# A change to a kernel

A Trainium2 kernel in Tile. Each change is traced through the code before it is run; then its result is given, and at the end why.

## The inputs

From the reference program:

~~~python
kernel_name = 'mk_seq_postln_d1_jaxref_r8_310f0e'
~~~

The reference program's inputs, by name, type and shape:

~~~text
L0_attn_x: float32 [16, 512, 128]
L0_attn_Wq: float32 [128, 128]
L0_attn_Wk: float32 [128, 128]
L0_attn_Wv: float32 [128, 128]
L0_attn_Wo: float32 [128, 128]
L0_attn_G1: float32 [128, 8]
L0_attn_G2: float32 [8, 128]
L0_attn_gamma: float32 [128]
L0_attn_beta: float32 [128]
L0_attn_theta: float32 [16, 1, 8]
L0_ffn_router_w: float32 [8, 128]
L0_ffn_rg: float32 [8, 128, 512]
L0_ffn_ru: float32 [8, 128, 512]
L0_ffn_rd: float32 [8, 512, 128]
L0_ffn_sg: float32 [128, 1024]
L0_ffn_su: float32 [128, 1024]
L0_ffn_sd: float32 [1024, 128]
~~~

## The kernel

This version passes the check below. Lines that stand in the diff are not repeated here, as marked.

~~~python
import math
from contextlib import ExitStack
import concourse.bass as bass
import concourse.tile as tile
from concourse import mybir
from concourse.bass import ds, ts
from concourse.masks import make_identity
from concourse._compat import with_exitstack
F32 = mybir.dt.float32
I32 = mybir.dt.int32
AF = mybir.ActivationFunctionType
ALU = mybir.AluOpType
AX = mybir.AxisListType
PSUM = bass.MemoryType.PSUM
DRAM = bass.MemoryType.DRAM
ORDERED = {mybir.EngineType.PE, mybir.EngineType.Activation, mybir.EngineType.DVE, mybir.EngineType.Pool}
P = 128
B, N, D = 16, 512, 128
NC = N // P
T = B * N
NT = T // P
E, CAP, IR, IS = 8, 1280, 512, 1024
NS = CAP // P
NSLOT = E * CAP
LN_EPS = 1e-5
RMS_EPS = 2.0 ** -23
FLT_MIN = 2.0 ** -126
C1 = 6.28125
C2 = 2029.0 / 2 ** 20
C3 = 2.0 * math.pi - C1 - C2
MAGIC = 1.5 * 2.0 ** 23
PI_BELOW = 3.141592
@with_exitstack
def tile_kernel(
    ctx: ExitStack,
    tc: tile.TileContext,
    x: bass.AP,
    xt: bass.AP,
    wqkv: bass.AP,
    wo: bass.AP,
    g1t: bass.AP,
    g2: bass.AP,
    gamma: bass.AP,
    beta: bass.AP,
    theta: bass.AP,
    router_t: bass.AP,
    rg: bass.AP,
    ru: bass.AP,
    rd: bass.AP,
    sg: bass.AP,
    su: bass.AP,
    sd: bass.AP,
    out: bass.AP,
):
    nc = tc.nc
    outv = out.rearrange("(t p) d -> p t d", p=P)
# ... lines 57 to 63 stand in the diff
    ident = keep.tile([P, P], F32, name="ident")
    make_identity(nc, ident)
    neghalf = keep.tile([P, NT], F32, name="neghalf")
    nc.gpsimd.memset(neghalf, -0.5)
    x1 = keep.tile([P, NT, D], F32, name="x1")
    x1T = keep.tile([P, T], F32, name="x1T")
    base = x1T.rearrange("p (t d) -> p t d", d=D)
    ms = keep.tile([P, NT], F32, name="ms")
    logits = keep.tile([P, NT, E], F32, name="logits")
    wts = keep.tile([P, 2, NT], F32, name="wts")
    idx = keep.tile([P, 2, NT], I32, name="idx")
    sg_sb = keep.tile([P, IS], F32, name="sg_sb")
    su_sb = keep.tile([P, IS], F32, name="su_sb")
    sd_sb = keep.tile([P, IS // P, D], F32, name="sd_sb")
    def ln_stats(src, mv, n):
        st = small.tile([P, n, 6], F32, tag="st", name="st")
        for c in range(n):
            nc.vector.bn_stats(st[:, c, :], src[:, c, :])
        for c in range(n):
            nc.vector.bn_aggr(mv[:, c, :], st[:, c, :])
    def rstd_of(var, n, eps):
        ve = small.tile([P, n], F32, tag="ve", name="ve")
        nc.vector.tensor_scalar(ve, var, eps, None, ALU.add)
        r = small.tile([P, n], F32, tag="rstd", name="rstd")
        nc.gpsimd.tensor_tensor(r, ve, neghalf[:, :n], ALU.pow)
# ... lines 89 to 99 stand in the diff
            sl = sp.tile([P, N], F32, tag="sl", name=f"sl_{b}_{i}")
            nc.scalar.activation(sl, pg, AF.Silu)
            h["s", i] = sl
        def up_half(i):
# ... lines 104 to 119 stand in the diff
                nc.vector.tensor_tensor(base[:, t, :], pd, x1[:, t, :], ALU.add)
        for i in range(IS // P):
            up.append(lambda i=i: gate_half(i))
            up.append(lambda i=i: up_half(i))
        for c in range(NC):
            for k in range(2):
                down.append(lambda c=c, k=k: down_half(c, k))
        return up, down
    down_of = {}
    def shared_order(seqs, psum):
        steps, behind = [], []
        for b in seqs:
            up, down = shared_steps(b, psum)
            down_of[b] = down
            steps += [(b, f) for f in up[:4]] + behind + [(b, f) for f in up[4:]]
# ... lines 135 to 148 stand in the diff
        xs, xts = {}, {}
# ... lines 150 to 164 stand in the diff
        nc.scalar.dma_start(wo_sb, wo)
        rw_sb = cst.tile([P, E], F32, name="rw_sb")
        nc.scalar.dma_start(rw_sb, router_t)
        gam = cst.tile([P, D], F32, name="gam")
        nc.scalar.dma_start(gam, gamma.partition_broadcast(P))
# ... lines 170 to 176 stand in the diff
        cst_tok = cst.tile([P, NC, 2, 16, 2, 8], F32, name="cst_tok")
# ... lines 178 to 211 stand in the diff
        )
        bmask = cst.tile([P, 64], F32, name="bmask")
        nc.gpsimd.memset(bmask, 1.0)
        nc.gpsimd.affine_select(
            bmask, bmask, pattern=[[-16, 8], [0, 8]], compare_op=ALU.is_ge, fill=0.0, base=0, channel_multiplier=1
        )
        nc.gpsimd.affine_select(
            bmask, bmask, pattern=[[16, 8], [0, 8]], compare_op=ALU.is_ge, fill=0.0, base=15, channel_multiplier=-1
        )
        rowi = cst.tile([P, 1], I32, name="rowi")
        nc.gpsimd.iota(rowi, pattern=[[0, 1]], base=0, channel_multiplier=1)
        nc.vector.tensor_scalar(rowi, rowi, 16, None, ALU.bitwise_and)
        bitf = cst.tile([P, 1], F32, name="bitf")
        nc.vector.tensor_copy(bitf, rowi)
        par = cst.tile([P, 2], F32, name="par")
        nc.vector.tensor_scalar(par[:, 0:1], bitf, -1.0 / 16, 1.0, ALU.mult, ALU.add)
        nc.vector.tensor_scalar(par[:, 1:2], bitf, 1.0 / 16, None, ALU.mult)
        expi = cst.tile([P, E], I32, name="expi")
        nc.gpsimd.iota(expi, pattern=[[1, E]], base=0, channel_multiplier=0)
        expf = cst.tile([P, E], F32, name="expf")
        nc.vector.tensor_copy(expf, expi)
        first = cst.tile([P, E], F32, name="first")
        nc.vector.tensor_scalar(first, expf, -1.0, float(E), ALU.mult, ALU.add)
        startrow = cst.tile([P, E], F32, name="startrow")
# ... lines 236 to 250 stand in the diff
            pq = ps_w.tile([P, 4, D], F32, tag="w", name=f"pq_{t}")
            nc.tensor.matmul(
                pq.rearrange("p a d -> p (a d)"), xts[b][:, ts(c, P)], W.rearrange("p a d -> p (a d)"),
                start=True, stop=True,
            )
            qk = wk2.tile([P, 2 * D], F32, tag="qk", name=f"qk_{t}")
            nc.scalar.activation(qk, pq[:, 0:2, :].rearrange("p a d -> p (a d)"), AF.Silu)
            if c == 0:
                gates[b] = wk2.tile([P, NC, D], F32, tag="gate", name=f"gate_{b}")
            nc.scalar.activation(gates[b][:, c, :], pq[:, 3, :], AF.Tanh, scale=0.5)
# ... lines 261 to 267 stand in the diff
                cst_tok[:, c].rearrange("p a h s d -> p (a h) s d"),
                ALU.mult,
            )
        def turn_over(t):
            hat = hats[t]
            pt = ps_w.tile([P, 2, 2, P], F32, tag="w", name=f"pt_{t}")
# ... lines 274 to 345 stand in the diff
            po = ps_w.tile([P, NC, D], F32, tag="w", name=f"po_{b}")
            for c in range(NC):
                nc.tensor.matmul(po[:, c, :], oT[:, ts(c, P)], wo_sb, start=True, stop=True)
            o = wk1.tile([P, NC, D], F32, tag="o", name=f"o_{b}")
            nc.vector.scalar_tensor_tensor(o, gate, 1.0, po, ALU.add, ALU.mult)
            nc.gpsimd.tensor_tensor(x_sb, x_sb, bet.unsqueeze(1).to_broadcast([P, NC, D]), ALU.add)
            yield
            mv = small.tile([P, NC, 2], F32, tag="mv", name="mv")
            ln_stats(o, mv, NC)
            r = rstd_of(mv[:, :, 1], NC, LN_EPS)
            yield
            w = wk1.tile([P, NC, D], F32, tag="w", name=f"w_{b}")
            for c in range(NC):
                nc.vector.scalar_tensor_tensor(
                    w[:, c, :], o[:, c, :], mv[:, c, 0:1], gam, ALU.subtract, ALU.mult
                )
            for c in range(NC):
                nc.vector.scalar_tensor_tensor(
                    w[:, c, :], w[:, c, :], r[:, c : c + 1], x_sb[:, c, :], ALU.mult, ALU.add
                )
            mv2 = small.tile([P, NC, 2], F32, tag="mv2", name="mv2")
            ln_stats(w, mv2, NC)
            r2 = rstd_of(mv2[:, :, 1], NC, LN_EPS)
            yield
            nb = small.tile([P, NC], F32, tag="nb", name="nb")
            nc.vector.scalar_tensor_tensor(nb, mv2[:, :, 0], -1.0, r2, ALU.mult, ALU.mult)
            nc.vector.tensor_tensor(ms[:, mine], r2, r2, ALU.mult)
            nc.vector.tensor_tensor(ms[:, mine], ms[:, mine], mv2[:, :, 1], ALU.mult)
            for c in range(NC):
                nc.scalar.activation(
                    x1[:, b * NC + c, :], w[:, c, :], AF.Identity, bias=nb[:, c : c + 1], scale=r2[:, c : c + 1]
                )
            yield
            px1 = ps_w.tile([P, N], F32, tag="w", name=f"px1_{b}")
            for c in range(NC):
                nc.tensor.transpose(px1[:, ts(c, P)], x1[:, b * NC + c, :], ident)
            nc.scalar.copy(x1T[:, ts(b, N)], px1)
            yield
            plg = ps_w.tile([P, NC, E], F32, tag="w", name=f"plg_{b}")
            for c in range(NC):
                nc.tensor.matmul(plg[:, c, :], x1T[:, ds(b * N + c * P, P)], rw_sb, start=True, stop=True)
            nc.vector.tensor_copy(logits[:, mine, :], plg)
        def route(b0, b1):
            t0, n = b0 * NC, (b1 - b0) * NC
            mine = slice(t0, t0 + n)
            def wide(name):
                return rp.tile([P, n, E], F32, tag=name, name=f"{name}_{b0}")
            def narrow(name):
                return rp.tile([P, n], F32, tag=name, name=f"{name}_{b0}")
            def by_token(t):
                return t.unsqueeze(2).to_broadcast([P, n, E])
            def by_expert(t):
# ... lines 398 to 437 stand in the diff
            self_ = sel.rearrange("p t e -> p (t e)")
# ... lines 439 to 465 stand in the diff
                out=xg_dram[:, :],
                out_offset=bass.IndirectOffsetOnAxis(ap=idx[:, k, t : t + 1], axis=0),
                in_=x1[:, t, :],
                in_offset=None,
                bounds_check=NSLOT - 1,
                oob_is_err=False,
            )
            tc.declare_no_dep(i.ins, group="scatter", reason="rows of different slots")
            tc.add_to_no_dep_group("scatter", i.ins)
        scatters = []
        def psum_a(kind):
            return ps_w, "w"
        feed = shared_order(range(NA), psum_a)
        ready = {}
        turns, todo = [], []
        def advance(gens):
# ... lines 482 to 536 stand in the diff
            rg_sb = wp.tile([P, IR], F32, tag="rg", name=f"rg_{e}")
            nc.sync.dma_start(rg_sb, rg[e])
            ru_sb = wp.tile([P, IR], F32, tag="ru", name=f"ru_{e}")
            nc.sync.dma_start(ru_sb, ru[e])
            rd_sb = wp.tile([P, IR // P, D], F32, tag="rd", name=f"rd_{e}")
            nc.sync.dma_start(rd_sb, rd[e].rearrange("(c p) d -> p c d", p=P))
            xg = wp.tile([P, NS, D], F32, tag="xg", name=f"xg_{e}")
# ... lines 544 to 550 stand in the diff
            return rg_sb, ru_sb, rd_sb, xgT
        ready = rows_of(0)
        for e in range(E):
            rg_sb, ru_sb, rd_sb, xgT = ready
            y = ep.tile([P, NS, D], F32, tag="y", name=f"y_{e}")
            for o0, n in parts:
                h = ep.tile([P, IR // P, N], F32, tag="eh", name=f"eh_{e}_{o0}")
                for i in range(IR // P):
                    pg = ps_g.tile([P, N], F32, tag="g", name=f"peg_{e}_{o0}_{i}")
                    nc.tensor.matmul(pg[:, :n], rg_sb[:, ts(i, P)], xgT[:, ds(o0, n)], start=True, stop=True)
                    pu = ps_g.tile([P, N], F32, tag="u", name=f"peu_{e}_{o0}_{i}")
                    nc.tensor.matmul(pu[:, :n], ru_sb[:, ts(i, P)], xgT[:, ds(o0, n)], start=True, stop=True)
                    sl = esp.tile([P, N], F32, tag="sl", name=f"esl_{e}_{o0}_{i}")
                    nc.scalar.activation(sl[:, :n], pg[:, :n], AF.Silu)
                    nc.vector.tensor_tensor(h[:, i, :n], sl[:, :n], pu[:, :n], ALU.mult)
                if o0 == parts[-1][0] and e + 1 < E:
                    ready = rows_of(e + 1)
                pd = ps_d.tile([P, NC, D], F32, tag="d", name=f"ped_{e}_{o0}")
                for c in range(n // P):
                    for i in range(IR // P):
                        nc.tensor.matmul(
                            pd[:, c, :], h[:, i, ts(c, P)], rd_sb[:, i, :],
                            start=(i == 0), stop=(i == IR // P - 1),
                        )
                nc.scalar.copy(y[:, o0 // P : (o0 + n) // P, :], pd[:, : n // P, :])
            nc.scalar.dma_start(y_dram[ts(e, CAP), :].rearrange("(c p) d -> p c d", p=P), y)
        pairs, stats, outs = {}, {}, {}
        def gather(t):
            pairs[t] = ys = gp.tile([P, 2, D], F32, tag="y", name=f"y_{t}")
            for k in range(2):
                nc.gpsimd.indirect_dma_start(
                    out=ys[:, k, :],
                    out_offset=None,
                    in_=y_dram[:, :],
                    in_offset=bass.IndirectOffsetOnAxis(ap=idx[:, k, t : t + 1], axis=0),
                    bounds_check=NSLOT,
                    oob_is_err=False,
                )
        def add_up(t):
            ys = pairs.pop(t)
            for k in range(2):
                nc.vector.scalar_tensor_tensor(
                    base[:, t, :], ys[:, k, :], wts[:, k, t : t + 1], base[:, t, :], ALU.mult, ALU.add
                )
            lot = lot_of[t]
            if t == lot[0]:
                stats[lot] = small.tile([P, NC, 2], F32, tag="mv", name="mv")
            ln_stats(base[:, t : t + 1, :], stats[lot][:, t - lot[0] : t - lot[0] + 1, :], 1)
        def root(lot):
            n = lot[1] - lot[0]
            outs[lot] = rstd_of(stats[lot][:, :n, 1], n, LN_EPS)
        def put_out(lot):
            n = lot[1] - lot[0]
            mv, rs = stats.pop(lot), outs.pop(lot)
            nb = small.tile([P, n], F32, tag="nb", name="nb")
            nc.vector.scalar_tensor_tensor(nb, mv[:, :n, 0], -1.0, rs, ALU.mult, ALU.mult)
            res = fp.tile([P, n, D], F32, tag="res", name=f"res_{lot[0]}")
            for c in range(n):
# ... lines 609 to 615 stand in the diff
            return (ps_d, "d") if kind == "d" else (ps_g, kind)
        with tc.manual_schedule(engines=ORDERED):
            steps = shared_order(range(NA, B), psum_c)
            downs = {b: 0 for b in range(NA, B)}
            LAG = 8
# ... lines 621 to 627 stand in the diff
                    if f in down_of[b]:
                        downs[b] += 1
                if g < NT and s >= 3 * g:
                    gather(g)
                    at[g] = s
                    g += 1
                if a < NT and a in at and s >= at[a] + LAG and (
                    a // NC < NA or downs[a // NC] >= 2 * (a % NC) + 2
                ):
                    add_up(a)
                    lot = lot_of[a]
# ... lines 639 to 650 stand in the diff
    import concourse.bacc as _bacc
    import concourse.tile as _tile
    from concourse import mybir as _mybir
    from concourse.bass_utils import run_bass_kernel_spmd as _run
    a = {k.removeprefix("L0_").removeprefix("attn_").removeprefix("ffn_"): _np.asarray(v) for k, v in inputs.items()}
    arrays = {
        "x": a["x"],
        "xt": a["x"].transpose(0, 2, 1),
        "wqkv": _np.concatenate([a["Wq"], a["Wk"], a["Wv"]], axis=1),
        "wo": a["Wo"],
        "g1t": a["G1"].T,
        "g2": a["G2"],
        "gamma": a["gamma"],
        "beta": a["beta"],
        "theta": a["theta"].reshape(128),
        "router_t": a["router_w"].T,
        "rg": a["rg"],
        "ru": a["ru"],
        "rd": a["rd"],
        "sg": a["sg"],
        "su": a["su"],
        "sd": a["sd"],
    }
    arrays = {k: _np.ascontiguousarray(v) for k, v in arrays.items()}
    nc = _bacc.Bacc("TRN2", target_bir_lowering=False, num_devices=1)
    args = [
        nc.dram_tensor(k, v.shape, _mybir.dt.from_np(v.dtype), kind="ExternalInput").ap()
        for k, v in arrays.items()
    ]
    o = nc.dram_tensor("o", (T, D), _mybir.dt.float32, kind="ExternalOutput").ap()
    with _tile.TileContext(nc) as tc:
        tile_kernel(tc, *args, o)
    r = _run(nc, [arrays], core_ids=[0])
    return r.results[0]["o"].reshape(B, N, D)
~~~

## The check

Each version is built for the chip and then run in the instruction-level simulator with its race detector on. The run must end, and the outputs must be finite and agree with the reference within bounds. A version can fail by a data race, a semaphore race, a deadlock, NaN or inf, wrong values, a read of memory that it has not written, or a refusal by the build. The simulator fills memory that was never written with NaN and refuses most reads of bytes that still belong to an earlier tile. Tile gives a tile its slot at its first write; tiles of one tag take their slots in the order in which the code first writes them, while other ready work may be reordered; a deadlock over slots is found when the kernel is built. The race detector takes semaphore waits and drains, with what follows from them, as order. Queue order serves between TensorE's matmuls and transposes, except in the row-tile case below; on another engine it does not order a compute instruction's write after an earlier compute instruction's read, whatever the distance. It also counts as data races, when nothing orders them, two engines on one PSUM bank and 32-partition quadrant, reads included; two matmuls from different row tiles of one tiling mode into one bank and quadrant; and two Pool instructions in which different Q7 cores both read or both write the same 16 partitions, the cores being counted from each operand's start partition. A wait on an engine's compute instruction covers its earlier compute instructions. Most reads of SBUF or PSUM bytes last written under another tensor's name are refused, padding included.

## Change 1, to the kernel above

~~~diff
--- before.py
+++ after.py
@@ -57,7 +57,7 @@
     keep = ctx.enter_context(tc.tile_pool(name="keep", bufs=1))
     dram = ctx.enter_context(tc.tile_pool(name="dram", bufs=1, space=DRAM))
     small = ctx.enter_context(tc.tile_pool(name="small", bufs=4))
-    hp = ctx.enter_context(tc.tile_pool(name="hid", bufs=2))
+    hp = ctx.enter_context(tc.tile_pool(name="hid", bufs=3))
     sp = ctx.enter_context(tc.tile_pool(name="sil", bufs=2))
     xg_dram = dram.tile([NSLOT, D], F32, name="xg_dram")
     y_dram = dram.tile([NSLOT + P, D], F32, name="y_dram")
@@ -89,11 +89,12 @@
         return r
     def shared_steps(b, psum):
         h = {}
+        half = IS // P // 2
         up, down = [], []
         seq = x1T[:, ts(b, N)]
         def gate_half(i):
-            if i == 0:
-                h[0] = hp.tile([P, IS // P, N], F32, tag="h", name=f"h_{b}")
+            if i % half == 0:
+                h[i // half] = hp.tile([P, half, N], F32, tag="h", name=f"h_{b}_{i}")
             pool, tag = psum("g")
             pg = pool.tile([P, N], F32, tag=tag, name=f"pg_{b}_{i}")
             nc.tensor.matmul(pg, sg_sb[:, ts(i, P)], seq, start=True, stop=True)
@@ -104,16 +105,15 @@
             pool, tag = psum("u")
             pu = pool.tile([P, N], F32, tag=tag, name=f"pu_{b}_{i}")
             nc.tensor.matmul(pu, su_sb[:, ts(i, P)], seq, start=True, stop=True)
-            nc.vector.tensor_tensor(h[0][:, i, :], h.pop(("s", i)), pu, ALU.mult)
+            nc.vector.tensor_tensor(h[i // half][:, i % half, :], h.pop(("s", i)), pu, ALU.mult)
         def down_half(c, k):
             if k == 0:
                 pool, tag = psum("d")
                 h["d"] = pool.tile([P, D], F32, tag=tag, name=f"pd_{b}_{c}")
             pd = h["d"]
-            n = IS // P // 2
-            for i in range(k * n, k * n + n):
+            for i in range(k * half, k * half + half):
                 nc.tensor.matmul(
-                    pd, h[0][:, i, ts(c, P)], sd_sb[:, i, :], start=(i == 0), stop=(i == IS // P - 1)
+                    pd, h[k][:, i - k * half, ts(c, P)], sd_sb[:, i, :], start=(i == 0), stop=(i == IS // P - 1)
                 )
             if k == 1:
                 t = b * NC + c
@@ -135,14 +135,15 @@
             behind = [(b, f) for f in down]
         return steps + behind
     NA = 7
-    groups = [(0, 4), (4, 8), (8, 11), (11, 13), (13, 15), (15, 16)]
+    groups = [(0, 3), (3, 6), (6, 9), (9, 12), (12, 14), (14, 16)]
     with ExitStack() as ph:
         cst = ph.enter_context(tc.tile_pool(name="cst", bufs=1))
         wk1 = ph.enter_context(tc.tile_pool(name="wk1", bufs=1))
         wk2 = ph.enter_context(tc.tile_pool(name="wk2", bufs=2))
-        wk3 = ph.enter_context(tc.tile_pool(name="wk3", bufs=3))
-        xp = ph.enter_context(tc.tile_pool(name="xp", bufs=4))
-        etp = ph.enter_context(tc.tile_pool(name="etp", bufs=8))
+        wk4 = ph.enter_context(tc.tile_pool(name="wk4", bufs=4))
+        wk6 = ph.enter_context(tc.tile_pool(name="wk6", bufs=6))
+        xp = ph.enter_context(tc.tile_pool(name="xp", bufs=3))
+        etp = ph.enter_context(tc.tile_pool(name="etp", bufs=4))
         rp = ph.enter_context(tc.tile_pool(name="route", bufs=1))
         ps_e = ph.enter_context(tc.tile_pool(name="ps_e", bufs=4, space=PSUM))
         ps_w = ph.enter_context(tc.tile_pool(name="ps_w", bufs=4, space=PSUM))
@@ -150,15 +151,16 @@
         def load_x(b):
             xts[b] = xT = wk2.tile([P, N], F32, tag="xT", name=f"xT_{b}")
             nc.sync.dma_start(xT, xt[b])
+        def load_x_tok(b):
             xs[b] = x_sb = xp.tile([P, NC, D], F32, tag="x_sb", name=f"x_{b}")
             nc.sync.dma_start(x_sb, x[b].rearrange("(c p) d -> p c d", p=P))
-        th_sb = cst.tile([P, D], F32, name="th_sb")
+        th_sb = wk2.tile([P, D], F32, tag="qk", name="th_sb")
         nc.sync.dma_start(th_sb, theta.partition_broadcast(P))
         W = cst.tile([P, 4, D], F32, name="W")
         nc.scalar.dma_start(W[:, 0:3, :], wqkv.rearrange("p (a d) -> p a d", d=D))
-        g1t_sb = cst.tile([8, D], F32, name="g1t_sb")
+        g1t_sb = wk2.tile([8, D], F32, tag="dm", name="g1t_sb")
         nc.scalar.dma_start(g1t_sb, g1t)
-        g2_sb = cst.tile([8, D], F32, name="g2_sb")
+        g2_sb = wk2.tile([8, D], F32, tag="dm", name="g2_sb")
         nc.scalar.dma_start(g2_sb, g2)
         load_x(0)
         wo_sb = cst.tile([P, D], F32, name="wo_sb")
@@ -170,7 +172,7 @@
         bet = cst.tile([P, D], F32, name="bet")
         nc.scalar.dma_start(bet, beta.partition_broadcast(P))
         load_x(1)
-        posi = cst.tile([P, NC], I32, name="posi")
+        posi = small.tile([P, NC], I32, tag="nb", name="posi")
         nc.gpsimd.iota(posi, pattern=[[P, NC]], base=0, channel_multiplier=1)
         pos = cst.tile([P, NC], F32, name="pos")
         nc.vector.tensor_copy(pos, posi)
@@ -178,34 +180,43 @@
         ang0 = wk1.tile([P, NC, D], F32, tag="o", name="ang0")
         for c in range(NC):
             nc.vector.tensor_scalar(ang0[:, c, :], th_sb, pos[:, c : c + 1], None, ALU.mult)
-        for s, (phase, turn) in enumerate([(math.pi / 2, 0.25), (0.0, 0.0)]):
-            k = wk2.tile([P, NC, D], F32, tag="oT", name="kturn")
-            nc.vector.tensor_scalar(k, ang0, 1.0 / (2.0 * math.pi), turn, ALU.mult, ALU.add)
-            nc.vector.tensor_scalar(k, k, MAGIC, MAGIC, ALU.add, ALU.subtract)
-            ang = wk1.tile([P, NC, D], F32, tag="w", name="ang")
-            last = ang0
-            for c in (C1, C2, C3):
-                nc.vector.scalar_tensor_tensor(ang, k, -c, last, ALU.mult, ALU.add)
-                last = ang
-            nc.vector.tensor_scalar(ang, ang, phase, -PI_BELOW, ALU.add, ALU.max)
-            nc.vector.tensor_scalar(ang, ang, PI_BELOW, None, ALU.min)
-            for c in range(NC):
-                nc.scalar.activation(
-                    cst_tok[:, c, 0, :, s, :], ang[:, c, :].rearrange("p (h d) -> p h d", d=8), AF.Sin
-                )
-        nc.vector.tensor_copy(
-            cst_tok[:, :, 1].rearrange("p c h s d -> p c (h s d)"), cst_tok[:, :, 0].rearrange("p c h s d -> p c (h s d)")
-        )
+        for c0, c1 in ((0, 1), (1, NC)):
+            for s, (phase, turn) in enumerate([(math.pi / 2, 0.25), (0.0, 0.0)]):
+                part = slice(c0, c1)
+                kf = wk2.tile([P, NC, D], F32, tag="oT", name="kturn")
+                k = kf[:, part, :]
+                nc.vector.tensor_scalar(k, ang0[:, part, :], 1.0 / (2.0 * math.pi), turn, ALU.mult, ALU.add)
+                nc.vector.tensor_scalar(k, k, MAGIC, MAGIC, ALU.add, ALU.subtract)
+                angf = wk2.tile([P, NC, D], F32, tag="gate", name="ang")
+                ang = angf[:, part, :]
+                last = ang0[:, part, :]
+                for c in (C1, C2, C3):
+                    nc.vector.scalar_tensor_tensor(ang, k, -c, last, ALU.mult, ALU.add)
+                    last = ang
+                nc.vector.tensor_scalar(ang, ang, phase, -PI_BELOW, ALU.add, ALU.max)
+                nc.vector.tensor_scalar(ang, ang, PI_BELOW, None, ALU.min)
+                for c in range(c0, c1):
+                    nc.scalar.activation(
+                        cst_tok[:, c, 0, :, s, :], angf[:, c, :].rearrange("p (h d) -> p h d", d=8), AF.Sin
+                    )
+            nc.vector.tensor_copy(
+                cst_tok[:, c0:c1, 1].rearrange("p c h s d -> p c (h s d)"),
+                cst_tok[:, c0:c1, 0].rearrange("p c h s d -> p c (h s d)"),
+            )
         pg = ps_w.tile([P, D], F32, tag="w", name="pg12")
         nc.tensor.matmul(pg, g1t_sb, g2_sb, start=True, stop=True)
         nc.vector.tensor_copy(W[:, 3, :], pg)
         nc.vector.tensor_scalar(wo_sb, wo_sb, 0.5, None, ALU.mult)
         ones = cst.tile([P, P], F32, name="ones")
         nc.vector.memset(ones, 1.0)
-        causal = cst.tile([P, P], F32, name="causal")
+        causal = wk4.tile([P, P], F32, tag="kT", name="causal")
         nc.gpsimd.affine_select(
             causal, ones, pattern=[[1, P]], compare_op=ALU.is_ge, fill=0.0, base=0, channel_multiplier=-1
         )
+        causal2 = cst.tile([P, 64], F32, name="causal2")
+        for u in range(2):
+            part = slice(64 * u, 64 * u + 64)
+            nc.vector.tensor_copy(causal2[part, :], causal[part, part])
         tri = cst.tile([P, P], F32, name="tri")
         nc.gpsimd.affine_select(
             tri, ones, pattern=[[1, P]], compare_op=ALU.is_gt, fill=0.0, base=0, channel_multiplier=-1
@@ -236,15 +247,13 @@
         nc.vector.tensor_scalar(startrow, expf, float(CAP), float(-NSLOT), ALU.mult, ALU.add)
         count = cst.tile([P, E], F32, name="count")
         nc.vector.memset(count, 0.0)
-        NVP = 4
+        NVP = 6
         vpads = []
         for i in range(NVP):
             vp = cst.tile([P, 4, 4, 40], F32, name=f"vpad{i}")
             nc.gpsimd.memset(vp, 0.0)
             vpads.append(vp)
-        zer = cst.tile([P, D], F32, name="zer")
-        nc.vector.memset(zer, 0.0)
-        nc.sync.dma_start(y_dram[ds(NSLOT, P), :], zer)
+        nc.sync.dma_start(y_dram[ds(NSLOT, P), :], vpads[-1].rearrange("p a b d -> p (a b d)")[:, :D])
         hats, qkt, ets, states, gates, oTs = {}, {}, {}, {}, {}, {}
         def project(t):
             b, c = divmod(t, NC)
@@ -261,7 +270,7 @@
             nc.scalar.copy(
                 vpads[t % NVP][:, :, :, 0:8], pq[:, 2, :].rearrange("p (a b d) -> p a b d", a=4, b=4)
             )
-            hats[t] = hat = wk2.tile([P, 2, 2 * D], F32, tag="hat", name=f"hat_{t}")
+            hats[t] = hat = wk4.tile([P, 2, 2 * D], F32, tag="hat", name=f"hat_{t}")
             nc.vector.tensor_tensor(
                 hat.rearrange("p a (h s d) -> p (a h) s d", s=2, d=8),
                 qk.rearrange("p (h d) -> p h d", d=8).unsqueeze(2).to_broadcast([P, 32, 2, 8]),
@@ -274,72 +283,111 @@
             for a in range(2):
                 for s in range(2):
                     nc.tensor.transpose(pt[:, a, s, :], hat[:, a, ts(s, P)], ident)
-            kT = wk2.tile([P, 2, P], F32, tag="kT", name=f"kT_{t}")
+            kT = wk4.tile([P, 2, P], F32, tag="kT", name=f"kT_{t}")
             nc.scalar.copy(kT, pt[:, 1])
-            q2 = wk2.tile([P, 2, 2, P], F32, tag="q2", name=f"q2_{t}")
+            q2 = wk4.tile([P, 2, 2, P], F32, tag="q2", name=f"q2_{t}")
             for j in range(2):
                 nc.scalar.activation(q2[:, :, j, :], pt[:, 0], AF.Copy, scale=par[:, j : j + 1])
-            qT = wk3.tile([P, 2, P], F32, tag="qT", name=f"qT_{t}")
+            qT = wk6.tile([P, 2, P], F32, tag="qT", name=f"qT_{t}")
             nc.scalar.copy(qT, pt[:, 0])
             qkt[t] = (kT, q2, qT)
-        def remember(t):
-            b, c = divmod(t, NC)
-            hat = hats.pop(t)
-            if c + 1 == NC:
-                return
-            vp = vpads[t % NVP]
-            pst = ps_w.tile([P, 2, 64], F32, tag="w", name=f"pst_{t}")
-            for s in range(2):
-                nc.tensor.matmul(
-                    pst[:, s, :], hat[:, 1, ts(s, P)], vp[:, 2 * s : 2 * s + 2, :, 0:8], start=True, stop=True
-                )
-            states[t] = new = wk3.tile([P, 2, 64], F32, tag="state", name=f"state_{t}")
-            mask = bmask.unsqueeze(1).to_broadcast([P, 2, 64])
-            if c == 0:
-                nc.vector.tensor_tensor(new, pst, mask, ALU.mult)
-            else:
-                add = wk2.tile([P, 2, 64], F32, tag="add", name=f"add_{t}")
-                nc.vector.tensor_tensor(add, pst, mask, ALU.mult)
-                nc.gpsimd.tensor_tensor(new, states[t - 1], add, ALU.add)
-        def energies(t):
-            kT, q2, _ = qkt[t]
-            pes = [ps_e.tile([P, 4, P], F32, tag="e", name=f"pe_{t}_{g}") for g in range(4)]
-            for s in range(2):
-                for g in range(4):
-                    rows = slice(32 * g, 32 * g + 32)
-                    nc.tensor.matmul(
-                        pes[g][:, 2 * s : 2 * s + 2, :], kT[rows, s, :], q2[rows, s, :, :], start=True, stop=True
-                    )
-            ets[t] = []
+        def remember(p):
+            first_pair = 2 * p % NC == 0
+            hx = [hats.pop(2 * p + x) for x in range(2)]
+            vx = [vpads[(2 * p + x) % NVP] for x in range(2)]
+            psts = [ps_w.tile([P, 2, 2, 64], F32, tag="w", name=f"pst_{p}_{u}") for u in range(2)]
+            for x in range(2):
+                last = not first_pair and x == 1
+                for s in range(2):
+                    for i in range(4):
+                        for u in range(1 if last else 2):
+                            rows = slice(64 * u, 64 * u + 64)
+                            nc.tensor.matmul(
+                                psts[u][32 * i : 32 * i + 32, x, s, :],
+                                hx[x][rows, 1, ds(s * P + 32 * i, 32)],
+                                vx[x][rows, 2 * s : 2 * s + 2, :, 0:8],
+                                start=True, stop=True,
+                            )
+            dm = wk2.tile([P, 2, 2, 2, 64], F32, tag="dm", name=f"dm_{p}")
+            for u in range(2):
+                n = 2 if first_pair or u == 0 else 1
+                nc.vector.tensor_tensor(
+                    dm[:, u, :n].rearrange("p x s v -> p (x s) v"),
+                    psts[u][:, :n].rearrange("p x s v -> p (x s) v"),
+                    bmask.unsqueeze(1).to_broadcast([P, 2 * n, 64]),
+                    ALU.mult,
+                )
+            st = wk2.tile([P, 4, 2, 64], F32, tag="state", name=f"state_{p}")
+            at = None if first_pair else states[p - 1][3]
+            states[p] = []
+            for x in range(2):
+                for u in range(2):
+                    if not first_pair and x == 1 and u == 1:
+                        break
+                    if at is None:
+                        at = dm[:, u, x]
+                    else:
+                        new = st[:, 2 * x + u]
+                        nc.gpsimd.tensor_tensor(new, at, dm[:, u, x], ALU.add)
+                        at = new
+                    states[p].append(at)
+        def energies(p):
+            pes = [ps_e.tile([P, 2, 4, 64], F32, tag="e", name=f"pe_{p}_{g}") for g in range(4)]
+            for x in range(2):
+                kT, q2, _ = qkt[2 * p + x]
+                for s in range(2):
+                    for g in range(4):
+                        rows = slice(32 * g, 32 * g + 32)
+                        for u in range(2):
+                            mine = slice(64 * u, 64 * u + 64)
+                            nc.tensor.matmul(
+                                pes[g][mine, x, 2 * s : 2 * s + 2, :], kT[rows, s, mine], q2[rows, s, :, mine],
+                                start=True, stop=True,
+                            )
+            ets[p] = []
             for g in range(4):
-                et = etp.tile([P, 4, P], F32, tag="et", name=f"et_{t}_{g}")
-                nc.vector.tensor_tensor(et, pes[g], causal.unsqueeze(1).to_broadcast([P, 4, P]), ALU.mult)
-                ets[t].append(et)
-        def values(t):
-            b, c = divmod(t, NC)
-            et, vpf = ets.pop(t), vpads[t % NVP].rearrange("p a b d -> p (a b d)")
-            _, _, qT = qkt.pop(t)
-            pout = ps_w.tile([P, P], F32, tag="w", name=f"pout_{t}")
-            if c > 0:
-                state = states.pop(t - 1) if c == NC - 1 else states[t - 1]
-                for a in (0, 2, 1, 3):
-                    s = a // 2
-                    nc.tensor.matmul(
-                        pout[32 * a : 32 * a + 32, :], state[:, s, ts(a % 2, 32)], qT[:, s, :],
-                        start=True, stop=False,
-                    )
-            for gg in range(2):
-                for j in range(2):
+                et = etp.tile([P, 2, 4, 64], F32, tag="et", name=f"et_{p}_{g}")
+                nc.vector.tensor_tensor(
+                    et.rearrange("p x h n -> p (x h) n"), pes[g].rearrange("p x h n -> p (x h) n"),
+                    causal2.unsqueeze(1).to_broadcast([P, 8, 64]), ALU.mult,
+                )
+                ets[p].append(et)
+        def values(p):
+            b, half = divmod(p, 2)
+            et = ets.pop(p)
+            vx = [vpads[(2 * p + x) % NVP].rearrange("p a b d -> p (a b d)") for x in range(2)]
+            qx = [qkt.pop(2 * p + x)[2] for x in range(2)]
+            pouts = [ps_w.tile([P, 2, 64], F32, tag="w", name=f"pout_{p}_{u}") for u in range(2)]
+            for x in range(2):
+                for u in range(2):
+                    if half == 0 and x == 0 and u == 0:
+                        continue
+                    i = 2 * x + u - 1
+                    state = states[p][i] if i >= 0 else states[p - 1][3]
                     for a in (0, 2, 1, 3):
-                        s, g = a // 2, 2 * (a % 2) + gg
-                        at = a * 160 + 32 * (2 * gg + j)
                         nc.tensor.matmul(
-                            pout[32 * a : 32 * a + 32, :], vpf[:, at : at + 32], et[g][:, 2 * s + j, :],
-                            start=(c == 0 and gg == 0 and j == 0), stop=(gg == 1 and j == 1),
+                            pouts[u][32 * a : 32 * a + 32, x, :], state[:, a // 2, ts(a % 2, 32)],
+                            qx[x][:, a // 2, ds(64 * u, 64)], start=True, stop=False,
                         )
-            if c == 0:
+            for x in range(2):
+                for gg in range(2):
+                    for j in range(2):
+                        for a in (0, 2, 1, 3):
+                            s, g = a // 2, 2 * (a % 2) + gg
+                            at = a * 160 + 32 * (2 * gg + j)
+                            for u in range(2):
+                                rows = slice(64 * u, 64 * u + 64)
+                                fresh = half == 0 and x == 0 and u == 0
+                                nc.tensor.matmul(
+                                    pouts[u][32 * a : 32 * a + 32, x, :],
+                                    vx[x][rows, at : at + 32], et[g][rows, x, 2 * s + j, :],
+                                    start=(fresh and gg == 0 and j == 0), stop=(gg == 1 and j == 1),
+                                )
+            if half == 0:
                 oTs[b] = wk2.tile([P, N], F32, tag="oT", name=f"oT_{b}")
-            nc.scalar.copy(oTs[b][:, ts(c, P)], pout)
+            oT = oTs[b][:, ts(half, 2 * P)].rearrange("p (x u n) -> p x u n", x=2, u=2)
+            for u in range(2):
+                nc.scalar.copy(oT[:, :, u, :], pouts[u])
         def after(b):
             mine = slice(b * NC, b * NC + NC)
             oT, gate, x_sb = oTs.pop(b), gates.pop(b), xs.pop(b)
@@ -398,40 +446,57 @@
                 return t.unsqueeze(1).to_broadcast([P, n, E])
             rms = narrow("rms")
             nc.vector.tensor_scalar(rms, ms[:, mine], RMS_EPS, None, ALU.add)
+            yield
             nc.gpsimd.tensor_tensor(rms, rms, neghalf[:, :n], ALU.pow)
             yield
             prob = wide("prob")
             nc.vector.tensor_tensor(prob, logits[:, mine, :], by_token(rms), ALU.mult)
+            yield
             top = narrow("top")
             nc.vector.tensor_reduce(top, prob, AX.X, ALU.max)
+            yield
             nc.vector.tensor_tensor(prob, prob, by_token(top), ALU.subtract)
+            yield
             nc.scalar.activation(prob, prob, AF.Exp)
             yield
             tot = narrow("tot")
             nc.vector.tensor_reduce(tot, prob, AX.X, ALU.add)
+            yield
             nc.vector.reciprocal(tot, tot)
+            yield
             nc.vector.tensor_tensor(prob, prob, by_token(tot), ALU.mult)
+            yield
             nc.vector.scalar_tensor_tensor(prob, prob, FLT_MIN, prob, ALU.is_ge, ALU.mult)
+            yield
             hots, tops = [], []
             tmp = wide("tmp")
             for k in range(2):
                 m = narrow(f"m{k}")
                 nc.vector.tensor_reduce(m, prob, AX.X, ALU.max)
+                yield
                 nc.vector.tensor_tensor(tmp, prob, by_token(m), ALU.is_equal)
+                yield
                 nc.vector.tensor_tensor(tmp, tmp, by_expert(first), ALU.mult)
+                yield
                 f = narrow(f"f{k}")
                 nc.vector.tensor_reduce(f, tmp, AX.X, ALU.max)
+                yield
                 hot = wide(f"hot{k}")
                 nc.vector.tensor_tensor(hot, tmp, by_token(f), ALU.is_equal)
+                yield
                 if k == 0:
                     nc.vector.scalar_tensor_tensor(prob, hot, -4.0, prob, ALU.mult, ALU.add)
+                    yield
                 hots.append(hot)
                 tops.append(m)
             both = narrow("both")
             nc.vector.tensor_tensor(both, tops[0], tops[1], ALU.add)
+            yield
             nc.vector.reciprocal(both, both)
+            yield
             for k in range(2):
                 nc.vector.tensor_tensor(wts[:, k, mine], tops[k], both, ALU.mult)
+                yield
             sel = wide("sel")
             nc.vector.tensor_tensor(sel, hots[0], hots[1], ALU.add)
             yield
@@ -439,27 +504,40 @@
             pin = ps_w.tile([P, 2, n, E], F32, tag="w", name=f"pin_{b0}")
             nc.tensor.matmul(pin[:, 0].rearrange("p t e -> p (t e)"), tri, self_, start=True, stop=True)
             nc.tensor.matmul(pin[:, 1].rearrange("p t e -> p (t e)"), ones, self_, start=True, stop=True)
+            inside = rp.tile([P, 2, n, E], F32, tag="inside", name=f"inside_{b0}")
+            nc.scalar.copy(inside, pin)
             sums = [rp.tile([P, n + 1, E], F32, tag=f"sum{i}", name=f"sum{i}_{b0}") for i in range(2)]
             nc.vector.tensor_copy(sums[0][:, 0, :], count)
-            nc.vector.tensor_copy(sums[0][:, 1:, :], pin[:, 1])
+            yield
+            nc.vector.tensor_copy(sums[0][:, 1:, :], inside[:, 1])
+            yield
             step, a = 1, 0
             while step <= n:
                 s0, s1 = sums[a], sums[1 - a]
                 nc.vector.tensor_tensor(s1[:, step:, :], s0[:, step:, :], s0[:, : n + 1 - step, :], ALU.add)
+                yield
                 nc.vector.tensor_copy(s1[:, :step, :], s0[:, :step, :])
+                yield
                 step, a = 2 * step, 1 - a
             nc.vector.tensor_copy(count, sums[a][:, n, :])
+            yield
             rank = sums[a][:, :n, :]
-            nc.vector.tensor_tensor(rank, rank, pin[:, 0], ALU.add)
+            nc.vector.tensor_tensor(rank, rank, inside[:, 0], ALU.add)
+            yield
             nc.vector.tensor_scalar(tmp, rank, float(CAP), None, ALU.is_lt)
+            yield
             nc.vector.tensor_tensor(rank, rank, by_expert(startrow), ALU.add)
+            yield
             nc.vector.tensor_tensor(rank, rank, tmp, ALU.mult)
+            yield
             for k in range(2):
                 nc.vector.tensor_tensor(tmp, rank, hots[k], ALU.mult)
+                yield
                 f = narrow(f"slot{k}")
                 nc.vector.tensor_reduce(f, tmp, AX.X, ALU.add)
+                yield
                 nc.vector.tensor_scalar(idx[:, k, mine], f, float(NSLOT), None, ALU.add)
-            yield
+                yield
             scatters.extend((k, t) for t in range(t0, t0 + n) for k in range(2))
         def scatter(k, t):
             i = nc.gpsimd.indirect_dma_start(
@@ -482,55 +560,71 @@
             for g in list(gens):
                 if next(g, gens) is gens:
                     gens.remove(g)
-        def shared(t, n):
+        def shared(p, n=1):
             for _ in range(n):
-                if feed and ready.get(feed[0][0], 10 ** 9) <= t:
+                if feed and ready.get(feed[0][0], 10 ** 9) <= p:
                     feed.pop(0)[1]()
+        def sprinkle(p, n):
+            for _ in range(n):
+                if todo and todo[0][0] <= p and next(todo[0][1], todo) is todo:
+                    todo.pop(0)
+            if scatters:
+                scatter(*scatters.pop(0))
+        NPAIR = NT // 2
         with tc.manual_schedule(engines=ORDERED):
-            t = -2
-            while t < NT + 1 or turns or todo or feed or scatters:
-                per = 1 if t <= NT else 2
-                if 0 <= t + 2 < NT:
-                    if (t + 2) % NC == 0 and 2 <= (t + 2) // NC + 1 < B:
-                        load_x((t + 2) // NC + 1)
-                    project(t + 2)
-                if t == 4:
+            p = -1
+            while p <= NPAIR or turns or todo or feed or scatters:
+                here, coming = 0 <= p < NPAIR, p + 1 < NPAIR
+                n = 5 if p <= NPAIR else 9
+                if coming:
+                    b, half = divmod(p + 1, 2)
+                    if half == 0 and 1 <= b < B - 1:
+                        load_x(b + 1)
+                    if half == 1:
+                        load_x_tok(b)
+                    project(2 * p + 2)
+                if p == 2:
                     nc.sync.dma_start(sg_sb, sg)
                     nc.sync.dma_start(su_sb, su)
                     nc.sync.dma_start(sd_sb, sd.rearrange("(c p) d -> p c d", p=P))
-                shared(t, per)
-                if 0 <= t + 1 < NT:
-                    turn_over(t + 1)
-                shared(t, per)
+                shared(p)
+                sprinkle(p, n)
+                if coming:
+                    project(2 * p + 3)
+                shared(p)
+                sprinkle(p, n)
                 advance(turns)
-                if 0 <= t + 1 < NT:
-                    remember(t + 1)
-                if 0 <= t < NT:
-                    energies(t)
-                if 0 <= t - 1 < NT:
-                    values(t - 1)
-                if 0 <= t - 1 < NT and (t - 1) % NC == NC - 1:
-                    b = (t - 1) // NC
+                if coming:
+                    turn_over(2 * p + 2)
+                shared(p)
+                sprinkle(p, n)
+                if coming:
+                    turn_over(2 * p + 3)
+                shared(p)
+                sprinkle(p, n)
+                advance(turns)
+                if 0 <= p - 1 < NPAIR:
+                    values(p - 1)
+                sprinkle(p, n)
+                if here:
+                    remember(p)
+                    energies(p)
+                sprinkle(p, n)
+                if 0 <= p - 1 < NPAIR and (p - 1) % 2 == 1:
+                    b = (p - 1) // 2
                     turns.append(after(b))
-                    ready[b] = t + 6
+                    ready[b] = p + 4
                     for b0, b1 in groups:
                         if b == b1 - 1:
-                            todo.append([t + 7, route(b0, b1)])
-                for item in list(todo):
-                    if t >= item[0] and item is todo[0] and next(item[1], todo) is todo:
-                        todo.remove(item)
-                for _ in range(3):
-                    if scatters:
-                        scatter(*scatters.pop(0))
-                t += 1
+                            todo.append([p + 4, route(b0, b1)])
+                p += 1
     with ExitStack() as ph:
         wp = ph.enter_context(tc.tile_pool(name="wexp", bufs=2))
         ep = ph.enter_context(tc.tile_pool(name="eio", bufs=2))
         esp = ph.enter_context(tc.tile_pool(name="esil", bufs=3))
         gp = ph.enter_context(tc.tile_pool(name="gath", bufs=12))
         fp = ph.enter_context(tc.tile_pool(name="fin", bufs=3))
-        ps_t = ph.enter_context(tc.tile_pool(name="ps_t", bufs=2, space=PSUM))
-        ps_g = ph.enter_context(tc.tile_pool(name="ps_g", bufs=2, space=PSUM))
+        ps_g = ph.enter_context(tc.tile_pool(name="ps_g", bufs=3, space=PSUM))
         ps_d = ph.enter_context(tc.tile_pool(name="ps_d", bufs=2, space=PSUM))
         parts = [(0, 512), (512, 512), (1024, 256)]
         def rows_of(e):
@@ -544,7 +638,7 @@
             nc.sync.dma_start(xg, xg_dram[ts(e, CAP), :].rearrange("(c p) d -> p c d", p=P))
             xgT = ep.tile([P, CAP], F32, tag="xgT", name=f"xgT_{e}")
             for o0, n in parts:
-                pt = ps_t.tile([P, N], F32, tag="t", name=f"ept_{e}_{o0}")
+                pt = ps_d.tile([P, N], F32, tag="d", name=f"ept_{e}_{o0}")
                 for c in range(n // P):
                     nc.tensor.transpose(pt[:, ts(c, P)], xg[:, o0 // P + c, :], ident)
                 nc.vector.tensor_copy(xgT[:, ds(o0, n)], pt[:, :n])
@@ -609,7 +703,9 @@
                 nc.scalar.activation(
                     res[:, c, :], base[:, lot[0] + c, :], AF.Identity, bias=nb[:, c : c + 1], scale=rs[:, c : c + 1]
                 )
-            nc.sync.dma_start(outv[:, lot[0] : lot[1], :], res)
+                if c == n - 1:
+                    nc.sync.dma_start(outv[:, lot[0] : lot[1], :], res)
+                yield
         lots = [(b * NC, b * NC + NC) for b in range(B - 1)] + [(t, t + 1) for t in range(NT - NC, NT)]
         lot_of = {t: lot for lot in lots for t in range(*lot)}
         def psum_c(kind):
@@ -621,7 +717,8 @@
             plan = {}
             g, a, s = 0, 0, 0
             at = {}
-            while s < len(steps) or a < NT or plan:
+            leaving = []
+            while s < len(steps) or a < NT or plan or leaving:
                 if s < len(steps):
                     b, f = steps[s]
                     f()
@@ -639,12 +736,15 @@
                     if a == lot[1] - 1:
                         wait = 3 if s < len(steps) else 0
                         plan.setdefault(s + wait, []).append(lambda lot=lot: root(lot))
-                        plan.setdefault(s + 2 * wait, []).append(lambda lot=lot: put_out(lot))
+                        plan.setdefault(s + 2 * wait, []).append(lambda lot=lot: leaving.append(put_out(lot)))
                     a += 1
                 for k in sorted(plan):
                     if k <= s:
                         for f in plan.pop(k):
                             f()
+                for _ in range(1 if s < len(steps) else NC):
+                    if leaving and next(leaving[0], plan) is plan:
+                        leaving.pop(0)
                 s += 1
 def kernel(**inputs):
     import numpy as _np
~~~

### Trace

1. The hunks, in order.
- `hid` goes from 2 to 3 buffers, and `h` is split into two half tiles per sequence, `h[0]` and `h[1]`.
- `groups` is regrouped. `wk3` is replaced by `wk4` and `wk6`, `xp` becomes 3 and `etp` 4.
- `load_x` is split. `th_sb`, `g1t_sb`, `g2_sb`, `posi` and `causal` borrow the tags `qk`, `dm`, `nb` and `kT`.
- The Sin table is built in two passes, using the tags `oT` and `gate`.
- `causal2` is new, `NVP` becomes 6, and the zero rows of `y_dram` come from `vpads[-1]`.
- `hat`, `kT`, `q2` and `qT` get deeper pools. `remember`, `energies` and `values` work on pairs of chunks split into 64-token blocks; the PSUM tiles are `psts[u]`, `pes[g]` and `pouts[u]`.
- `route` yields more often and copies `pin` into `inside`.
- The main loop runs over pairs with `sprinkle`.
- `ps_t` goes, `ps_g` becomes 3, and `put_out` becomes a generator.

2. Hidden tiles. `up[:4]` covers i = 0, 1, so it writes only the first half of sequence b. `behind` then reads both halves of b-1, and `up[4:]` allocates the second half of b at i = 4. Three half tiles are live at most, and `bufs=3` holds them. In `down_half`, `h[k][:, i - k * half, ...]` gives indices 0..3 for both k. This closes.

3. Does SBUF still fit? Per partition in bytes:
- keep: 81920; hid: 3 x 8192 = 24576; sil: 4096; small: about 1024.
- cst: about 28992, with six vpads at 2560 and `cst_tok` at 8192.
- wk1: 4096; wk2 (xT, qk, gate, oT, dm, state): 22528.
- wk4: 8192 + 4096 + 8192 = 20480; wk6: 6144; xp: 6144; etp: 8192.
- route at n = 12: about 4160.

The total is about 212352 against about 208 KiB. It is tight and fits on the printed tiles. In the second phase PSUM uses 3 + 3 + 2 = 8 banks.

4. Rotations at iteration p. `project` and `turn_over` make chunks 2p+2 and 2p+3, `values(p-1)` consumes 2p-2 and 2p-1, and `energies(p)` reads 2p and 2p+1.
- `qT` needs six tiles, and `wk6` has six. `vpads[t % 6]` likewise spans six chunks.
- `kT`, `q2` and `hat` need four each, and have four. `causal` holds a `kT` slot only until the `causal2` copies.
- `ets` of p-1 are read by `values(p-1)` before `energies(p)` writes new ones, so four suffice.
- `st` of p takes the slot of p-2, whose last reader is `values(p-1)` at the latest, issued earlier.

No slot cycle appears.

5. Borrowed tags. `g1t_sb` and `g2_sb` fill both `dm` slots and are read by the `pg12` matmul, before `dm_0`. `th_sb` is read by `ang0` before the `qk` tiles need both slots. `vpads[-1]` is zeroed in full before its DMA; `project(5)` writes it later, and Tile tracks that write after read. This closes.

6. `remember`: for x = 1 of a second pair, u = 1 is skipped, so `psts[1][:, 1]` stays unwritten. The reader takes `n = 1` there, so only `[:, :1]` is read. The first pair gives four states and the second three; `values` needs `i = 2*x+u-1`, at most 2, or `states[p - 1][3]`. Indices close.

7. Are there row-tile conflicts? `psts[u]` receives only rows 64u, and `pes[g]` only rows 32g. `pouts[u]` receives full-height K = 128 state matmuls and then K = 64 matmuls from rows 64u only; two different row tiles of one tiling mode never share its bank. Every `remember` and `energies` matmul has `start=True, stop=True`, so one start clearing the bits of earlier finished columns is harmless there.

8. Do the accumulation groups in `pouts[u]` survive one another? The tile is `[P, 2, 64]`, 512 bytes per partition in one bank. For each a, quadrant a holds columns 0..63 (x = 0) and 64..127 (x = 1), two separate groups. The state loop is `for x` / `for u` with `start=True, stop=False`, and runs completely before the second `for x` loop, whose matmuls add with `start=(fresh and gg == 0 and j == 0)`.

The Trainium skill's PSUM page states that a matmul with first_mm clears the written bits over the whole 2 KiB bank on each quadrant it writes, and that a later matmul without it overwrites wherever the bit is clear.

9. Trip p = 1 (half = 1), u = 0, quadrant a = 0:
- State x = 0, `start=True`: columns 0..63 hold the state term, bits set.
- State x = 1, `start=True`: all bits of the bank's quadrant are cleared, then columns 64..127 are written and their bits set. Columns 0..63 keep data with clear bits.
- Values x = 0, gg = 0, j = 0, `start=False`: bits of 0..63 are clear, so the product overwrites the state term. The other three terms accumulate.
- Values x = 1: bits are set, so the terms add correctly.

The x = 0 block therefore loses everything that earlier tokens contributed through `states[p - 1][3]`. The same happens for u = 1.

10. Trip p = 0 (half = 0). For u = 0, x = 0 is skipped by `continue`, and x = 1 writes its state with `start=True`. Then values x = 0 is `fresh`, so its first matmul has `start=True` and clears the bits of 64..127. The first x = 1 value matmul then overwrites the x = 1 state. For u = 1, the x = 1 state start clears x = 0, as in step 9. PE order makes this the same on every schedule, because matmuls complete in program order.

Could interleaving over `a` rescue it? No: each a is its own quadrant, and the two x groups share each quadrant. The old `pout` held one group per quadrant over all 128 columns, so it had no second start.

11. Is the loss visible? `nc.scalar.copy(oT[:, :, u, :], pouts[u])` passes these sums to the output projection and the layer norm. Whole 64-token blocks lack the linear-attention prefix, which also changes the routing logits. The values stay finite: each overwritten element holds a real product.

12. Remaining places. `ready[b] = p + 4` with p = 2b+2 opens the shared MLP at 2b+6. `after(b)` writes `x1T` in its fifth segment, at 2b+5 with two advances per iteration, so the reads follow. `route` also starts at 2b+6, after `logits`. `inside` is written by the scalar copy before its readers. `put_out` is drained by `while ... or leaving`. Nothing fails here.

13. Weighing. Space is tight but fits, the rotations hold, and no race or deadlock is visible. The certain fault is in `values`: two open accumulation groups per bank and quadrant, each begun with a start flag, so the second start makes the first group's state term be overwritten. The forecast is finite but wrong outputs.

Verdict before the run: it gives wrong values (chance of passing: 10 in 100).

### Result

The version deadlocked.

~~~text
DeadlockException: Deadlock detected!
Tile x_3_1526 (needed by I-1527, InstDMACopy from kernel.py::156) is waiting for a slot of tag 'x_sb' of pool 'xp' (bufs=3); all of that tag's slots are held by x_0_284, x_1_612, x_2_1049.
Tile xT_4_1291 (needed by I-1292, InstDMACopy from kernel.py::153) is waiting for a slot of tag 'xT' of pool 'wk2' (bufs=2); all of that tag's slots are held by xT_2_411, xT_3_826.
Tile gate_2_832 (needed by I-833, InstActivation from kernel.py::269) is waiting for a slot of tag 'gate' of pool 'wk2' (bufs=2); all of that tag's slots are held by gate_0_247, gate_1_417.
If the tiles on a line above must be live at the same time, raise bufs= for their tag or give some of them another tag.
  line 781, in kernel: with _tile.TileContext(nc) as tc:
~~~

## Trying a fix

The message's last line decides: gate_2 waits for a slot of tag 'gate' (bufs=2) held by gate_0 and gate_1. project writes gate_b at p = 2b - 1, so project(8) writes gate_2 at p = 3. The turn after(0) is appended at the end of p = 2, and at p = 3 the moved advance(turns) follows project(8) and project(9). Activation stops at gate_2; DVE's hat_9 needs its later qk_9 and precedes the read of gate_0. The waits of x_3 and xT_4 follow. A repair must order that read before project(2 * p + 2); moving the first advance does it without a third 2048-byte slot, for which the trace's total has no room. Steps 8 to 10 hold too: values must close each x group before starting the next.

~~~diff
--- before.py
+++ after.py
@@ -370,5 +370,4 @@
                             qx[x][:, a // 2, ds(64 * u, 64)], start=True, stop=False,
                         )
-            for x in range(2):
                 for gg in range(2):
                     for j in range(2):
@@ -577,4 +576,5 @@
                 here, coming = 0 <= p < NPAIR, p + 1 < NPAIR
                 n = 5 if p <= NPAIR else 9
+                advance(turns)
                 if coming:
                     b, half = divmod(p + 1, 2)
@@ -594,5 +594,4 @@
                 shared(p)
                 sprinkle(p, n)
-                advance(turns)
                 if coming:
                     turn_over(2 * p + 2)
~~~

after(b) now reads gate_b at the head of p = 2b + 3, before project writes gate_{b+2}, so two slots suffice; there are still two advances per iteration. Its x1T write stays in p = 2b + 5, before ready. Dropping the second x loop finishes the x = 0 sums before x = 1 starts, so the cleared bits no longer matter. Space is unchanged but tight by the trace. Remaining risks are a hidden race between K = 128 and K = 64 matmuls, or a later slot cycle; a pass is more likely than not. Chance of passing: 77 in 100.

The patched version passed the check.

The build now completes and the outputs agree with the reference, so the patch cures the deadlock; it was not run on a chip. The two parts were run together, so the loop merge is not proven by itself. The segment of `after` run by the first advance now stands ahead of both `project` calls instead of behind them. "A repair must order that read before project(2 * p + 2)" is too strong. By the printed lines, a place directly after that call would still put the read ahead of hat_9 on DVE, and the read does not need gate_2. That placement was not run. "The message's last line decides" is wrong: it is the third tile line. "values must close each x group" is too strong: one group per bank and quadrant would also serve.

## Why change 1 failed

The rule comes from the code's order: under `tc.manual_schedule(engines=ORDERED)`, which covers Activation and DVE, a write that needs a slot holds up its engine until the last reader of the tile in that slot has finished. That reader must therefore not depend, by its data or by the order of its own engine, on that write or on work queued behind it. In the passing kernel, `after(0)` was appended at t = 4 and advanced at t = 5, before `project(8)` at t = 6.

The start flags follow steps 8 to 10; the old `pout` had one group per quadrant.

On a chip. The build stops while the instructions are being ordered, so no program exists and nothing reaches a chip.

The trace in hindsight. Step 4 went wrong. It listed `qT`, `vpads`, `kT`, `q2`, `hat`, `ets` and `st`, then concluded "No slot cycle appears", and step 13 repeated this. The two-buffer `gate` tag was never walked through, although the change moves both the call to `project` and the place of `advance(turns)`. Step 12 timed `after` only for `x1T` and `logits`, and that timing is right: segment 5 falls in trip 2b+5. The same count gives trip 2b+3 for its start, which is the trip that writes the gate tile of b+2.

The byte total of step 3 recounts to 212352. The start-flag fault of steps 8 to 11 follows from the Trainium skill's PSUM page; its wrong values were not run, because the build stopped first. The patched version does not have that fault.

To carry over. When a change reorders a software pipeline under a manual schedule, walk every rotating tag, untouched ones included: for each new write, check that neither the last reader of the tile it displaces nor the work ahead of that reader on its own ordered engine waits for the new write or for work queued behind it.
